# A change to a kernel

A Trainium2 kernel in raw Bass. Each change is traced through the code before it is run; then its result is given, and at the end why.

## The inputs

From the reference program:

~~~python
kernel_name = 'mk_audio_tower_d2_tok_aud1d768_r4_3c252b'
~~~

The reference program's inputs, by name, type and shape:

~~~text
x: float32 [8, 120000]
L0_tok_conv_w0: float32 [128, 1, 10]
L0_tok_ln_g0: float32 [128]
L0_tok_ln_b0: float32 [128]
L0_tok_conv_w1: float32 [128, 128, 3]
L0_tok_ln_g1: float32 [128]
L0_tok_ln_b1: float32 [128]
L0_tok_conv_w2: float32 [128, 128, 3]
L0_tok_ln_g2: float32 [128]
L0_tok_ln_b2: float32 [128]
L0_tok_conv_w3: float32 [128, 128, 3]
L0_tok_ln_g3: float32 [128]
L0_tok_ln_b3: float32 [128]
L0_tok_conv_w4: float32 [128, 128, 3]
L0_tok_ln_g4: float32 [128]
L0_tok_ln_b4: float32 [128]
L0_tok_conv_w5: float32 [128, 128, 2]
L0_tok_ln_g5: float32 [128]
L0_tok_ln_b5: float32 [128]
L0_tok_conv_w6: float32 [128, 128, 2]
L0_tok_ln_g6: float32 [128]
L0_tok_ln_b6: float32 [128]
L0_tok_fln_g: float32 [128]
L0_tok_fln_b: float32 [128]
L0_tok_proj_w: float32 [128, 192]
L0_tok_proj_b: float32 [192]
L0_attn_log_A_real: float32 [128]
L0_attn_A_imag: float32 [128]
L0_attn_B_re: float32 [128, 192]
L0_attn_B_im: float32 [128, 192]
L0_attn_C_re: float32 [192, 128]
L0_attn_C_im: float32 [192, 128]
L0_attn_D: float32 [192]
L0_attn_log_dt: float32 [128]
L0_ffn_gate_w: float32 [192, 4]
L0_ffn_gate_b: float32 [4]
L0_ffn_gate_center: float32 [4]
L0_ffn_w1: float32 [4, 192, 768]
L0_ffn_b1: float32 [4, 768]
L0_ffn_w2: float32 [4, 768, 192]
L0_ffn_b2: float32 [4, 192]
L1_attn_ln_g: float32 [192]
L1_attn_ln_b: float32 [192]
L1_attn_Wi: float32 [192, 384]
L1_attn_bi: float32 [384]
L1_attn_Wf_conv: float32 [192, 192, 3]
L1_attn_bf_conv: float32 [192]
L1_attn_af: float32 [192]
L1_attn_bf: float32 [192]
L1_attn_cf: float32 [192]
L1_attn_df: float32 [192]
L1_attn_Wb_conv: float32 [192, 192, 3]
L1_attn_bb_conv: float32 [192]
L1_attn_ab: float32 [192]
L1_attn_bb: float32 [192]
L1_attn_cb: float32 [192]
L1_attn_db: float32 [192]
L1_attn_Wo: float32 [192, 192]
L1_attn_bo: float32 [192]
L1_ffn_phi: float32 [64, 16, 192]
L1_ffn_ln_g: float32 [64, 192]
L1_ffn_ln_b: float32 [64, 192]
L1_ffn_w1: float32 [64, 192, 384]
L1_ffn_b1: float32 [64, 384]
L1_ffn_w2: float32 [64, 384, 192]
L1_ffn_b2: float32 [64, 192]
~~~

## The kernel

This version passes the check below. Parts that the changes do not touch are left out, as marked.

~~~python
import concourse.bass as bass
from concourse import mybir
from contextlib import ExitStack
F32 = mybir.dt.float32
BF16 = mybir.dt.bfloat16
I32 = mybir.dt.int32
ALU = mybir.AluOpType
ACT = mybir.ActivationFunctionType
AX = mybir.AxisListType
P = 128
B = 8
SAMPLES = 120000
C = 128
TAPS0, STRIDE0 = 10, 5
EPS = 1e-5
CHUNK = 4096
POS = CHUNK // P
WIN = STRIDE0 * (POS - 1) + TAPS0
HALF = POS // 2
WINH = STRIDE0 * (HALF - 1) + TAPS0
STEP = CHUNK * STRIDE0
CHUNKS = -(-B * SAMPLES // STEP)
PAIRS = POS // 2
PARTS = 6
ROWS = PARTS * TAPS0
SPLIT = [(0, 0), (0, 1), (1, 0), (0, 2), (2, 0), (1, 1)]
def view(ap, dims, offset=0):
    return bass.AP(ap.tensor, ap.offset + offset, [list(ap.ap[0])] + [list(d) for d in dims])
def bcast(ap, n):
    return bass.AP(ap.tensor, ap.offset, [list(d) for d in ap.ap] + [[0, n]])
# ... lines 31 to 36 stand in the diff
L0_END = {3: (0, 1)}
INPUT_OF = {1: 0, 2: 1, 3: 2, 4: 3}
EDGE, BLOCK = 4, P + 4
BLOCKS = {0: POS, 1: POS // 2, 2: POS // 4, 3: POS // 8}
# ... lines 41 to 53 left out
D = 192
# ... lines 55 to 59 left out
SEQ = TOK * TPB
TILES = B * TPB
N_EXPERT, HID = 4, 768
HC = HID // P
ROUTED = (B * SEQ + N_EXPERT * (P - 1)) // P
SOFT_E, SLOT, SOFT_H = 64, 16, 384
SLOTS = SOFT_E * SLOT
SC = SLOTS // P
# ... lines 68 to 76 left out
def setup(nc, T, S, io):
    with nc.Block() as block:
        @block.sync
        def _(sp):
# ... lines 81 to 87 stand in the diff
            for r in range(HALF):
                sp.dma_start(T["band"][STRIDE0 * r:STRIDE0 * r + TAPS0, TAPS0 * r:TAPS0 * (r + 1)],
                             T["gram"][:, :]).then_inc(S["band_loaded"], 16)
            sp.wait_ge(S["cols_loaded"], 16)
            sp.wait_ge(S["readout_loaded"], 16)
        @block.gpsimd
        def _(pool):
            pool.memset(T["ident"][:, :], 0.0).then_inc(S["ident_zero"], 1)
            pool.wait_ge(S["ident_zero"], 1)
            pool.affine_select(out=T["ident"][:, :], in_=T["ident"][:, :], compare_op=ALU.not_equal,
# ... lines 98 to 109 left out
        def _(dve):
# ... lines 111 to 128 left out
            dve.tensor_copy(T["w0c"][:, :], T["psT"][:, 0:TAPS0]).then_inc(S["w0c_copied"], 1)
            dve.wait_ge(S["gram_done"], 1)
            dve.tensor_copy(T["gram"][:, :], T["psT"][0:TAPS0, 16:16 + TAPS0]).then_inc(S["gram_ready"], 1)
# ... lines 132 to 148 left out
        def _(act):
            act.wait_ge(S["ident_ready"], 1)
            act.activation(T["identb"][:, :], T["ident"][:, :], ACT.Copy).then_inc(S["identb_ready"], 1)
            act.wait_ge(S["w0_split"], 1)
            act.wait_ge(S["pool_zero"], 1)
            for slot in range(2):
                for n, (_, part) in enumerate(SPLIT):
                    r = slot * ROWS + n * TAPS0
                    act.dma_start(T["w60"][r:r + TAPS0, slot, :], T["w0parts"][:, part, :])\
                        .then_inc(S["w60_loaded"], 16)
def x_chunk(io, c):
    return bass.AP(io["x"].tensor, io["x"].offset + c * STEP, [[STEP // P, P], [1, WIN]])
def stream(nc, T, S, io):
    lbuf = {0: T["l0"], 1: T["l1"], 2: T["l2"], 3: T["l3"]}
# ... lines 163 to 169 stand in the diff
        return GROUPS[g] + ((NG * j + g) % BANKS, g % 2, count(j, g), P * j)
    END = (CHUNKS + 1) * NG
    TAIL = [(4, 0, 0, 0, END + 1, P * CHUNKS), (3, 0, 1, 1, END + 2, 0), (4, 0, 0, 0, END + 3, P * (CHUNKS + 1))]
# ... lines 173 to 188 left out
    def products(pe, e, in_the_middle=None):
        layer, half, bank, _, _, _ = e
        src = lbuf[INPUT_OF[layer]]
        for t, m in enumerate(out_blocks(layer, half)):
            if t == 2 and in_the_middle:
                in_the_middle()
            for k in range(3):
                at = tap(layer, m, k)
                mm = pe.matmul(psY[bank][:, t * C:(t + 1) * C], src[:, at:at + P],
                               T["wt"][:, 3 * (layer - 1) + k, :], start=(k == 0), stop=(k == 2))
        mm.then_inc(S["conv_done"], 1)
    def transposes(pe, e):
# ... lines 201 to 203 left out
        for t in range(tiles(layer)):
            mm = pe.transpose(psT[:, t * P:(t + 1) * P], T["yn"][:, par, t * C:(t + 1) * C], T["ident"][:, :])
        mm.then_inc(S["turned"], 1)
# ... lines 207 to 213 stand in the diff
            q = 8 * half + n
            mm = pe.transpose(psPb[0:2 * ROWS, n * P:(n + 1) * P],
                              p60[:, 2 * q:2 * q + 2, :].rearrange("p a r -> p (a r)"), T["identb"][:, :])
# ... lines 217 to 227 stand in the diff
        for h in range(2):
            mm = pe.matmul(psPX[:, h * HALF * TAPS0:(h + 1) * HALF * TAPS0], T["xT"][0:WINH, h, :],
                           T["band"][0:WINH, :], start=True, stop=True)
        mm.then_inc(S["gram_applied"], 1)
    def layer0(pe, c, i):
        if i % 4 == 0:
            pe.wait_ge(S["patch_copied"], 2 * c + i // 4 + 1)
        if not isinstance(c, int) or 8 * c + i >= 2:
# ... lines 236 to 246 left out
    def gelu(act, e, carry=None):
# ... lines 248 to 251 left out
        if layer < 4 and BLOCKS[layer] - 1 in blocks:
            buf, at = lbuf[layer], block_at(layer, BLOCKS[layer] - 1)
# ... lines 254 to 263 left out
    def gelu0(act, c, i):
        act.wait_ge(S["l0_done"], 8 * c + i + 1)
        if i == 6:
            last = block_at(0, POS - 2)
            act.wait_ge(S["l0_ready"], 8 * c + i)
            act.activation(view(T["l0"][:, :], [[BLOCK, 2]], last - 1),
                           view(T["l0"][:, :], [[BLOCK, 2]], last + P - 1), ACT.Copy).then_inc(S["carried0"], 1)
# ... lines 271 to 275 left out
    def stats(dve, e):
# ... lines 277 to 282 left out
        dve.tensor_scalar(T["var"][:, par, 0:n], T["ss"][:, par, 0:n], 1.0 / C, EPS, ALU.mult, ALU.add)\
            .then_inc(S["var_ready"], 1)
    def normalise(dve, e):
        layer, _, bank, par, number, _ = e
        n = tiles(layer)
        dve.wait_ge(S["rstd_ready"], number)
        dve.wait_ge(S["turned"], number - 2)
        dve.tensor_tensor(T["yn"][:, par, 0:n * C].rearrange("p (t c) -> p t c", c=C),
                          psY[bank][:, 0:n * C].rearrange("p (t c) -> p t c", c=C),
                          bcast(T["rstd"][:, par, 0:n], C), ALU.mult).then_inc(S["normed"], 1)
    def copy_patches(dve, c, half):
        dve.wait_ge(S["patch_turned"], 2 * c + half + 1)
        if not (isinstance(c, int) and c == 0):
# ... lines 296 to 298 left out
    def copy_windows(dve, c):
        dve.wait_ge(S["window_turned"], c + 1)
        dve.tensor_copy(T["xT"][0:WINH, :, :].rearrange("r a p -> r (a p)"), psPX[0:WINH, 0:2 * P])\
            .then_inc(S["window_copied"], 1)
# ... lines 303 to 309 stand in the diff
        dve.wait_ge(S["zsum"], c + 1)
        dve.tensor_scalar(T["zvar"][:, :], T["zs"][:, :], 1.0 / C, EPS, ALU.mult, ALU.add)\
            .then_inc(S["zvar_ready"], 1)
    def split_patches(dve, c, part):
        def at(n):
            return p60[:, :, n * TAPS0:(n + 1) * TAPS0]
# ... lines 316 to 322 stand in the diff
                dve.wait_ge(S["patch_turned"], 2 * c)
            dve.tensor_copy(at(high[0]), T["scaled"][:, :, :]).then_inc(S["scaled_ready"], 1)
            dve.wait_ge(S["scaled_ready"], 5 * c + 2)
            dve.tensor_tensor(T["rest"][:, :, :], T["scaled"][:, :, :], at(high[0]), ALU.subtract)\
                .then_inc(S["scaled_ready"], 1)
            dve.wait_ge(S["scaled_ready"], 5 * c + 3)
            dve.tensor_copy(at(middle[0]), T["rest"][:, :, :]).then_inc(S["scaled_ready"], 1)
        else:
            dve.wait_ge(S["scaled_ready"], 5 * c + 4)
            dve.tensor_tensor(at(low[0]), T["rest"][:, :, :], at(middle[0]), ALU.subtract)
            for n in high[1:]:
                dve.tensor_copy(at(n), at(high[0]))
            dve.tensor_copy(at(middle[1]), at(middle[0])).then_inc(S["scaled_ready"], 1)
            dve.wait_ge(S["scaled_ready"], 5 * c + 5)
            dve.nop().then_inc(S["patch_ready"], 1)
    def root(pool, e):
        layer, _, _, par, number, _ = e
        n = tiles(layer)
        pool.wait_ge(S["var_ready"], number)
        pool.wait_ge(S["normed"], number - 2)
        pool.tensor_tensor(T["rstd"][:, par, 0:n], T["var"][:, par, 0:n], T["minus_half"][:, 0:n], ALU.pow)\
            .then_inc(S["rstd_ready"], 1)
    def patch_root(pool, c, part):
        pool.wait_ge(S["zvar_ready"], c + 1)
        s = slice(part * POS // 4, (part + 1) * POS // 4)
        pool.tensor_tensor(T["zrstd"][:, s], T["zvar"][:, s], T["minus_half"][:, 0:POS // 4], ALU.pow)\
            .then_inc(S["zrstd_ready"], 1)
    psQ = T["psQ"]
    seq, u, uA, uB = T["seq"], T["u"], T["uA"], T["uB"]
    cos, sin = T["cosT"][:, 0:LEN], T["sinT"][:, 0:LEN]
# ... lines 353 to 365 stand in the diff
        at = (L4_FIRST + k) // 2 + (2 * b + half) * SEQ + t * TOK
        return T["l4"][:, (L4_FIRST + k) % 2, at:at + TOK]
# ... lines 368 to 443 left out
    def pe_scores(pe, b):
        pe.wait_ge(S["vT_ready"], 2 * b + 2)
        for t in range(TPB):
            at, o = slice(t * TOK, (t + 1) * TOK), psQ[0:TOK, t * N_EXPERT:(t + 1) * N_EXPERT]
# ... lines 448 to 507 left out
    def act_copy_u(act, b, part):
        act.wait_ge(S["u_turned"], 2 * b + part + 1)
        act.activation((uA, uB)[part][:, 0:SEQ], psQ[:, 0:SEQ], ACT.Copy).then_inc(S["uT_ready"], 1)
    def act_copy_v(act, b, part):
        act.wait_ge(S["v_turned"], 2 * b + part + 1)
        act.activation((uA, uB)[part][:, 0:SEQ], psQ[:, 0:SEQ], ACT.Copy).then_inc(S["vT_ready"], 1)
# ... lines 514 to 544 left out
    def dve_normalise56(dve, b, i):
# ... lines 546 to 551 left out
        dve.tensor_tensor(T["yn5"][0:TOK, :].rearrange("p (t c) -> p t c", c=C),
                          psQ[0:TOK, 0:TPB * C].rearrange("p (t c) -> p t c", c=C),
                          bcast(T["rstd5"][0:TOK, 0:TPB], C), ALU.mult).then_inc(S["q_norm"], 1)
    def dve_norm_stats(dve, get):
# ... lines 556 to 561 left out
        dve.tensor_scalar(T["cvar"][0:TOK, 0:TPB], T["cmv"][0:TOK, :, 1], EPS, None, ALU.add).then_inc(S["cvar"], 1)
# ... lines 563 to 604 left out
    def dve_rotate_states(dve, b, part):
# ... lines 606 to 612 left out
        if part == 2:
            chain_link(dve.tensor_tensor(seq[:, 3, :], gr, sin, ALU.mult))
            dve.tensor_tensor(seq[:, 5, :], seq[:, 2, :], seq[:, 3, :], ALU.add).then_inc(S["x_ready"], 1)
# ... lines 616 to 630 left out
    def dve_scores(dve, b):
# ... lines 632 to 636 left out
        dve.tensor_tensor(T["z"][0:TOK, TPB * b:TPB * (b + 1), :], psQ[0:TOK, 0:TPB * E].rearrange("p (t e) -> p t e", e=E),
                          shift, ALU.add).then_inc(S["z_read"], 1)
# ... lines 639 to 710 left out
    def pool_add_gain(pool, b):
        pool.wait_ge(S["ssm_blink"], 2 * b + 1)
        hb = T["h"][0:TOK, TPB * b:TPB * (b + 1), :]
        pool.tensor_tensor(hb, hb, T["uD"][0:TOK, :, :], ALU.add).then_inc(S["ssm_blink"], 1)
# ... lines 715 to 730 left out
            pool_norm_root(pool, 3 * b + 2)
    with nc.Block() as block:
# ... lines 733 to 742 stand in the diff
                sp.dma_start(T[name][rows], io[name]).then_inc(S["small_loaded"], 16)
            sp.dma_start(T["mcol"][:, 0:15], io["mcol"]).then_inc(S["small_loaded"], 16)
            for name, n in (("rows", 3 * D), ("gate_row", 2 * N_EXPERT)):
# ... lines 746 to 752 stand in the diff
        @block.tensor
# ... lines 754 to 760 stand in the diff
            patch_transposes(pe, 0, 1)
            layer0s(pe, 0, range(8))
            for j in range(CHUNKS):
                for g in range(NG):
# ... lines 765 to 774 stand in the diff
                        patch_transposes(pe, j + 1, 1)
                    layer0s(pe, j + 1, L0_END.get(g, ()))
                    pe_chain(pe, *chain_at(j, g))
            transposes(pe, event(CHUNKS - 1, 6))
            transposes(pe, event(CHUNKS - 1, 7))
# ... lines 780 to 817 left out
        def _(dve):
            for name, n in (("normed", NG), ("turned", NG - LAG), ("h_ready", NG - LAG), ("summed", NG),
                            ("squared", NG), ("var_ready", NG), ("rstd_ready", NG), ("conv_done", NG), ("zz_done", 1)):
# ... lines 821 to 823 left out
            for c in range(2):
                copy_windows(dve, c)
# ... lines 826 to 848 stand in the diff
                    if g == 7:
                        split_patches(dve, j + 2, 1)
# ... lines 851 to 878 left out
def norm_stats(dve, T, S, link, k, get, width):
# ... lines 880 to 885 left out
    dve.tensor_scalar(T["nvar"][0:TOK, 0:TPB], T["mv"][0:TOK, :, 1], EPS, None, ALU.add).then_inc(S["nvar"], 1)
# ... lines 887 to 915 left out
def ssm_tables(dve, T, S):
# ... lines 917 to 944 left out
    dve.tensor_scalar(col["ay"], col["ay"], -1.0, TWO_PI / 4, ALU.mult, ALU.add).then_inc(S["ssm_angle"], 1)
# ... lines 946 to 997 left out
        mm = pe.transpose(pB[:, t * TOK:(t + 1) * TOK], src[0:TOK, b % 2, t, D2:D], T["ident"][0:TOK, 0:TOK])
    return mm
def gate(nc, T, S, io):
    ps = T["ps"]
    pR, pN = ps[3], ps[4]
    E = N_EXPERT
    with nc.Block() as block:
        @block.sync
        def _(sp):
            for name in ("upper", "steps"):
                sp.dma_start(T[name][:], io[name]).then_inc(S["weights_loaded"], 16)
            src = bass.AP(io["w1b"].tensor, D2 * N_EXPERT * HID, [[1, P], [P, N_EXPERT * HC], [1, 1]])
            sp.dma_start(T["b1T"][:, :].rearrange("p (n o) -> p n o", o=1), src, allow_slow_non_contiguous=True)\
                .then_inc(S["weights_loaded"], 16)
            sp.wait_ge(S["zero_ready"], 3)
            sp.dma_start(T["b2"][0:1, :], io["b2"]).then_inc(S["weights_loaded"], 16)
            src = bass.AP(T["zero"][:, :].tensor, 0, [[D, P], [0, ROUTED], [1, D]])
            sp.dma_start(io["sorted"].rearrange("(n p) d -> p n d", p=P), src).then_inc(S["cleared"], 16)
            sp.dma_start(T["phA"][:, :], io["phiA"]).then_inc(S["soft_loaded"], 16)
            sp.dma_start(T["phB"][HIGH, :], io["phiB"]).then_inc(S["soft_loaded"], 16)
            sp.dma_start(T["egA"][:, :, :], io["egA"]).then_inc(S["soft_loaded"], 16)
            sp.dma_start(T["egB"][:, :, :], io["egB"]).then_inc(S["soft_loaded"], 16)
# ... lines 1020 to 1027 stand in the diff
            pool.memset(T["w1b"][LOW, :, :], 0.0).then_inc(S["zero_ready"], 1)
            pool.memset(T["b2"][:, :], 0.0).then_inc(S["zero_ready"], 1)
            pool.memset(T["zero"][:, :], 0.0).then_inc(S["zero_ready"], 1)
            pool.memset(T["eB"][:, :, :], 0.0)
            pool.memset(T["one"][:, :], 1.0).then_inc(S["one_ready"], 1)
            pool.memset(T["phs"][:, 4 * SLOT:5 * SLOT], -0.5)
        @block.tensor
        def _(pe):
            pe.wait_ge(S["mask_ready"], 1)
            pe.wait_ge(S["weights_loaded"], 4 * 16)
# ... lines 1038 to 1046 left out
        def _(dve):
# ... lines 1048 to 1051 left out
            dve.tensor_tensor(z, z, bcast(top, E), ALU.subtract).then_inc(S["z_ready"], 1)
# ... lines 1053 to 1078 left out
            at = view(steps[:, TILES:TILES + ROUTED], [[1, ROUTED], [0, E - 1]])
# ... lines 1080 to 1093 left out
def routed_ffn(nc, T, S, io):
    ps = T["ps"]
    pH, pX, pO = (ps[0:2], ps[2:4]), (ps[4], ps[5]), (ps[6], ps[7])
# ... lines 1097 to 1103 left out
    with nc.Block() as block:
# ... lines 1105 to 1133 left out
        def _(pool):
# ... lines 1135 to 1138 left out
            for n, (_, rows) in enumerate(PHI):
                pool.wait_ge(S["phi_sum"], n + 1)
                s = T["phs"]
                pool.tensor_tensor(s[0:rows, (2 + n) * SLOT:(3 + n) * SLOT], s[0:rows, n * SLOT:(n + 1) * SLOT],
                                   s[0:rows, 4 * SLOT:5 * SLOT], ALU.pow).then_inc(S["phi_root"], 1)
        @block.tensor
        def _(pe):
            def turn_rows(i):
# ... lines 1147 to 1151 left out
                pe.transpose(pX[i % 2][:, P:2 * P], r[:, i, D2:D], T["ident"][:, :]).then_inc(S["rows_turned"], 1)
# ... lines 1153 to 1177 left out
            for i in range(ROUTED + 1):
# ... lines 1179 to 1181 left out
                    turn_rows(i + 1)
                if i >= 1:
# ... lines 1184 to 1189 stand in the diff
                e = act.value_load(T["expert"][0:1, i:i + 1], min_val=0, max_val=N_EXPERT - 1)
                for n in range(2):
                    act.wait_ge(S["hidden_done"], 2 * i + n + 1)
                    for c in range(HC // 2):
                        at = n * (HC // 2) + c
                        ins = act.activation(G[:, i % 2, at * P:(at + 1) * P], pH[i % 2][n][:, c * P:(c + 1) * P], ACT.Gelu,
                                             bias=T["b1T"][:, bass.ds(e * HC + at, 1)])
                    ins.then_inc(S["hidden"], 1)
        @block.vector
        def _(dve):
            def copy_rows(i):
# ... lines 1201 to 1203 left out
                dve.tensor_copy(eA[:, i % 2, :], pX[i % 2][:, 0:P])
                dve.tensor_copy(eB[D2:P, i % 2, :], pX[i % 2][D2:P, P:2 * P]).then_inc(S["rows_copied"], 1)
            def copy_out(i):
# ... lines 1207 to 1212 stand in the diff
                phi_link(dve.reduce_sum(s, sq[0:rows, :].rearrange("d (n p) -> d p n", p=SLOT), axis=AX.X))
                dve.tensor_scalar(s, s, 1e-6, None, ALU.add).then_inc(S["phi_sum"], 1)
            copy_rows(0)
            for i in range(ROUTED + 1):
                if i == ROUTED // 2:
                    for n, (name, rows) in enumerate(PHI):
                        dve.wait_ge(S["phi_root"], n + 1)
                        phi = T[name][:, :].rearrange("d (n p) -> d n p", p=SLOT)
                        root = view(T["phs"][0:rows, (2 + n) * SLOT:(3 + n) * SLOT], [[0, SOFT_E], [1, SLOT]])
# ... lines 1222 to 1227 left out
def two_way_scan(nc, T, S, io):
    ps = T["ps"]
    pA, pB, pX, pC, pO = ps[0], ps[1], [ps[2], ps[3]], [ps[4], ps[5], ps[6]], [ps[7], ps[1]]
# ... lines 1231 to 1235 left out
    with nc.Block() as block:
# ... lines 1237 to 1333 left out
        def _(dve):
            def norm(b):
# ... lines 1336 to 1340 left out
                at = lambda t: a[0:TOK, b % 2, t, :]
# ... lines 1342 to 1345 left out
                norm_apply(dve, T, at, lambda t: xh[0:TOK, 0, t, :]).then_inc(S["xh_ready"], 1)
            dve.wait_ge(S["sig"], 1)
            dve.tensor_scalar(three(LOGIT), three(LOGIT), 1.0, None, ALU.add).then_inc(S["sig"], 1)
# ... lines 1349 to 1392 left out
def dispatch(nc, T, S, io):
# ... lines 1394 to 1400 left out
        after = k - FIRST
# ... lines 1402 to 1404 left out
        after = max(k - FIRST, 0)
        return PAIRS_B * (after // SC) + min(after % SC, PAIRS_B)
    pX = ps[0:4]
# ... lines 1408 to 1411 left out
    with nc.Block() as block:
        @block.tensor
        def _(pe):
            def turn(b):
                pe.wait_ge(S["q_ready"], b + 1)
                if b >= 2:
                    pe.wait_ge(S["xs_read"], SC // 2 * (b - 1) - 2)
# ... lines 1419 to 1425 left out
            def logits(b, i):
# ... lines 1427 to 1430 left out
                if i == 0 and b >= 2:
                    pe.wait_ge(S["xs_read"], SC // 2 * (b - 1))
# ... lines 1433 to 1450 left out
            def slot_weights_turned(k, at):
                pe.wait_ge(S["edt_ready"], k + 1)
                if pairs_before(at) >= 1:
                    pe.wait_ge(S["ht_read"], 2 * pairs_before(at))
# ... lines 1455 to 1468 left out
            def slot_inputs(b, p):
# ... lines 1470 to 1476 left out
                mm.then_inc(S["xs_done"], 1)
            def slot_inputs_turned(k, chunks):
                p = k % PAIRS_B
                if k == 0:
                    pe.wait_ge(S["xs2_padded"], 1)
                pe.wait_ge(S["hat_ready"], k + 1)
# ... lines 1483 to 1488 left out
                mm.then_inc(S["ht_done"], 1)
# ... lines 1490 to 1515 left out
        def _(act):
            def copy_q(b):
                act.wait_ge(S["q_turned"], b + 1)
                act.activation(qA[:, b % 2, :], pQ[0][:, 0:SEQ], ACT.Copy).then_inc(S["qT_ready"], 1)
                act.activation(qB[:, b % 2, :], pQ[1][:, 0:SEQ], ACT.Copy).then_inc(S["qT_ready"], 1)
            def read_logits(b, t):
                k = TPB * b + t
                act.wait_ge(S["lg_max"], k + 1)
# ... lines 1524 to 1527 left out
                act.activation(L[0:TOK, b % 2, t, :], pL[t % 2][0:TOK, :], ACT.Copy).then_inc(S["lg_read"], 1)
# ... lines 1529 to 1531 left out
            def copy_slot_inputs(k):
                b, p = k // PAIRS_B, k % PAIRS_B
                act.wait_ge(S["ht_done"], k + 1)
                for name, r, at in (("H1", P, 0), ("H2", D2, 2 * P)):
# ... lines 1536 to 1543 stand in the diff
                    act.wait_ge(S["lt_max"], k + 1)
                    if k >= 3:
                        act.wait_ge(S["ed_turned"], k - 2)
                    act.activation(EDT[:, k % 3, 0:LEN], pT[k % 2][:, 0:LEN], ACT.Exp, bias=T["ltm"][:, k % 2:k % 2 + 1],
                                   accum_out=T["zd"][:, k:k + 1]).then_inc(S["edt_ready"], 1)
                    act.wait_ge(S["ect_turned"], k + 1)
                    half, place = c // (SC // 2), c % (SC // 2)
                    if place == 0 and b >= 1:
                        act.wait_ge(S[f"ect_stored{half}"], 16 * b)
                    act.activation(ECT[:, half, place, :], pC[:, 0:SEQ], ACT.Copy).then_inc(S["ect_read"], 1)
                if b + 1 < B and c in TILE_AT:
# ... lines 1555 to 1560 stand in the diff
        def _(sp):
            for b in range(B):
                for half in range(2):
# ... lines 1564 to 1570 left out
        def _(pool):
            norm_root(pool, T, S, 2 * B)
            pool.memset(T["xs2"][:, :, :, D:2 * P], 0.0).then_inc(S["xs2_padded"], 1)
            for b in range(B + 1):
                if b + 1 < B:
                    norm_root(pool, T, S, 2 * B + b + 1)
                if b >= 1:
                    pool.wait_ge(S["xvar"], b)
                    pool.tensor_tensor(T["xrstd"][:, :], T["xv"][:, :], T["minus_half"][:, 0:SC], ALU.pow)\
                        .then_inc(S["xroot"], 1)
        @block.vector
        def _(dve):
            def norm(b):
                link = Link(dve, S["soft_nlink"], 2, b)
                norm_stats(dve, T, S, link, 2 * B + b, lambda t: htile(T, b, t), D)
                norm_apply(dve, T, lambda t: htile(T, b, t), lambda t: q[0:TOK, b % 3, t, :]).then_inc(S["q_ready"], 1)
            def token_max(b, t):
                k = TPB * b + t
                dve.wait_ge(S["lg_done"], k + 1)
                if k >= 2:
                    dve.wait_ge(S["lg_read"], k - 1)
# ... lines 1592 to 1606 stand in the diff
                for c in range(SC):
                    ins = dve.bn_stats(T["xbn"][:, c, :], T["xs2"][:, c // 2, c % 2, 0:D])
                link(ins)
# ... lines 1610 to 1616 stand in the diff
                    c = 2 * p + cc
                    ins = dve.tensor_scalar(T["xs2"][:, p, cc, 0:D], T["xs2"][:, p, cc, 0:D], T["xmv"][:, c, 0:1],
                                            T["xrstd"][:, c:c + 1], ALU.subtract, ALU.mult)
                ins.then_inc(S["hat_ready"], 1)
# ... lines 1621 to 1623 left out
            def ed_read(k):
                b, c = k // SC, k % SC
                dve.wait_ge(S["ed_turned"], k + 1)
                if c == 0 and b >= 2:
                    dve.wait_ge(S["xs_done"], SC // 2 * (b - 1))
# ... lines 1629 to 1633 left out
            for k in range(STEPS + 2):
# ... lines 1635 to 1637 left out
                if k < STEPS:
# ... lines 1639 to 1641 left out
                    dve.tensor_reduce(T["ltm"][:, k % 2:k % 2 + 1], pT[k % 2][:, 0:LEN], AX.X, ALU.max, negate=True)\
                        .then_inc(S["lt_max"], 1)
                if k >= 2:
                    ed_read(k - 2)
                if c == 1 and b + 1 < B:
                    norm(b + 1)
# ... lines 1648 to 1661 stand in the diff
            dve.reciprocal(T["rzc"][0:TOK, :], T["zc"][0:TOK, :])
RING = 4
# ... lines 1664 to 1666 left out
def experts(nc, T, S, io):
# ... lines 1668 to 1670 left out
    n_rows = B * SLOT
    def load(sp, n, r):
        sp.dma_start(T["w12"][:, r, :], bass.AP(io["w12"].tensor, n * P * W, [[W, P], [1, W]]))\
            .then_inc(S[f"expert_loaded{r}"], 16)
        sp.dma_start(T["w1x"][:, r, :], bass.AP(io["w1x"].tensor, n * (D2 + 1) * SOFT_H, [[SOFT_H, D2 + 1], [1, SOFT_H]]))\
            .then_inc(S[f"expert_loaded{r}"], 16)
    with nc.Block() as block:
# ... lines 1678 to 1720 left out
        def _(act):
# ... lines 1722 to 1725 left out
            def copy(n, r, stored):
                act.wait_ge(S["expert_out"], n + 1)
                act.wait_ge(S[f"y_stored{r}"], stored)
                act.activation(T["ye"][:, r, :], pY[r % 2][:, 0:D], ACT.Copy).then_inc(S["expert_read"], 1)
# ... lines 1730 to 1761 left out
def combine(nc, T, S, io):
    pO = T["ps"][0:2]
    with nc.Block() as block:
# ... lines 1765 to 1785 left out
        def _(dve):
# ... lines 1787 to 1793 left out
            for b in range(B):
                if b + 1 < B:
                    bias(b + 1)
                for t in range(TPB):
# ... lines 1798 to 1802 left out
                    dve.scalar_tensor_tensor(out=T["o"][0:n, k % 4, :], in0=pO[k % 2][0:n, 0:D], scalar=T["rzc"][0:n, k:k + 1],
                                             in1=htile(T, b, t)[0:n], op0=ALU.mult, op1=ALU.add).then_inc(S["mix_out"], 1)
# ... lines 1805 to 1817 left out
def program(nc, io):
    with ExitStack() as ctx:
# ... lines 1820 to 1822 left out
        T, S, made = {}, {}, []
        pairs = [ctx.enter_context(nc.psum_tensor(f"banks{i}", [P, 1024], F32)) for i in range(4)]
        psum = [pairs[i // 2][:, i % 2 * 512:(i % 2 + 1) * 512] for i in range(8)]
        T["ps"], T["pairs"] = psum, pairs
        T["psY"], T["psQ"], T["psT"], T["psL"], T["psPX"] = psum[0:3], psum[3], psum[4], psum[5:7], psum[7]
        early_names = ("wt_loaded w0_loaded gram_ready band_loaded w0_split w60_loaded ident_zero identb_ready "
                       "pool_zero dve w0_centred wt_centred w0c_ready w0c_copied gram_done normed l0_ready "
                       "h_ready conv_done turned patch_ready zz_done patch_copied patch_turned window_turned "
                       "window_copied gram_applied l0_done summed squared carried0 carried1 carried2 carried3 "
                       "var_ready rstd_ready zsum zvar_ready zrstd_ready scaled_ready x_loaded cols_loaded "
                       "ident_ready ssm_exp ssm_r ssm_angle ssm_link rows_loaded small_loaded readout_loaded "
                       "q_conv q_sq q_sum q_var q_rstd q_norm q_turn q_out cvar croot chain_link tok_turned tok_normed tok_back "
                       "tok_affine tok_projected tok_out u_ready u_turned uT_ready ssm_in Bu_ready x_ready ssm_out y_ready "
                       "ssm_blink v_ready v_turned vT_ready scores_ready z_read").split()
        for name in early_names:
            S[name] = nc.alloc_semaphore(name=name)
        late_names = ("nvar nroot "
                     "weights_loaded mask_ready "
                     "z_ready ez_ready gate_link xh_ready xh_turned two_out "
# ... lines 1842 to 1848 stand in the diff
                      "zero_ready cleared one_ready scattered ranks_ready expert_ready rows_ready "
                       "routed_done routed_stored rows_copied rows_turned hidden hidden_done ffn_loaded0 ffn_loaded1 ffn_loaded2 ffn_loaded3 ffn_loaded4 ffn_loaded5 "
                       "routed_out mix_ahead0 mix_ahead1 mix_ahead2 gathered0 gathered1 gathered2 gathered3 gathered4 gathered5 gathered6 gathered7 routed_loaded0 "
                       "routed_loaded1 routed_loaded2 routed_loaded3 routed_loaded4").split()
        sb("ident", [P, P])
# ... lines 1854 to 1860 left out
        at = 0
# ... lines 1862 to 1868 left out
        with ExitStack() as weights:
# ... lines 1870 to 1896 left out
            with ExitStack() as conv:
# ... lines 1898 to 1906 left out
                with ExitStack() as early:
                    def se(name, shape, dt=F32):
                        sb(name, shape, dt, early)
                    se("identb", [P, P], BF16)
                    se("wmean", [P, 16])
                    se("w0T", [TAPS0, C])
                    se("w0mean", [TAPS0, 1])
                    se("w0parts", [TAPS0, 3, C], BF16)
                    se("w0rest", [TAPS0, C])
                    se("w0c", [P, TAPS0])
# ... lines 1917 to 1923 stand in the diff
                    se("zvar", [P, POS])
                    se("zrstd", [P, POS])
                    se("scaled", [P, POS, TAPS0])
                    se("rest", [P, POS, TAPS0])
                    se("p60", [P, POS, ROWS], BF16)
                    se("p60T", [2 * ROWS, PAIRS, P], BF16)
                    se("l0", [P, BLOCK * BLOCKS[0]])
                    se("l1", [P, BLOCK * BLOCKS[1]])
                    se("l2", [P, BLOCK * BLOCKS[2]])
                    se("l3", [P, BLOCK * BLOCKS[3]])
# ... lines 1934 to 2002 left out
        with ExitStack() as soft:
# ... lines 2004 to 2007 left out
            with ExitStack() as disp:
                def sd(name, shape, dt=F32):
                    sb(name, shape, dt, disp)
                sd("q", [TOK, 3, TPB, D])
                sd("qA", [P, 2, SEQ])
                sd("qB", [P, 2, SEQ])
                sd("L", [TOK, 2, TPB, SLOTS])
                sd("EC", [TOK, 2, TPB, SLOTS])
                sd("EDT", [P, 3, LEN])
                sd("ED", [TOK, 2, TPB, SLOTS])
                sd("ECT", [P, 2, SC // 2, SEQ])
# ... lines 2019 to 2025 stand in the diff
                sd("xv", [P, SC])
                sd("xrstd", [P, SC])
# ... lines 2028 to 2045 left out
def kernel(**inputs):
# ... lines 2047 to 2052 left out
    at, ff, tw = (lambda n, p=p: a[p + n] for p in ("L0_attn_", "L0_ffn_", "L1_attn_"))
# ... lines 2054 to 2099 left out
    io = {k: nc.dram_tensor("in_" + k, v.shape, mybir.dt.from_np(v.dtype), kind="ExternalInput").ap()
          for k, v in arrays.items()}
    io["out"] = nc.dram_tensor("out", [B, LEN, D], F32, kind="ExternalOutput").ap()
    for name in ("sorted", "routed"):
        io[name] = nc.dram_tensor(name, [ROUTED * P, D], F32, kind="Internal").ap()
    io["ect"] = nc.dram_tensor("ect", [B, P, SC, SEQ], F32, kind="Internal").ap()
    io["ys"] = nc.dram_tensor("ys", [B, SLOTS, D], F32, kind="Internal").ap()
# ... lines 2107 to 2109 left out
~~~

## The check

Each version is built for the chip and then run in the instruction-level simulator with its race detector on. The run must end, and the outputs must be finite and agree with the reference within bounds. A version can fail by a data race, a semaphore race, a deadlock, NaN or inf, wrong values, a read of memory that it has not written, or a refusal by the build. The simulator fills memory that was never written with NaN and refuses most reads of bytes that still belong to an earlier tile.

## Change 1, to the kernel above

~~~diff
--- before.py
+++ after.py
@@ -31,6 +31,7 @@
 GROUPS = [(1, 0), (1, 1), (1, 2), (1, 3), (4, 0), (3, 0), (2, 0), (2, 1)]
 NG = len(GROUPS)
 BANKS = 3
+XS_RING = 4
 LAG = 2
 L0_MIDDLE = {5: (3,), 6: (5,), 7: (7,)}
 L0_BEHIND = {4: (2,), 5: (4,), 6: (6,)}
@@ -81,7 +82,8 @@
             sp.dma_start(T["wt"][:, :, :], io["conv_w"]).then_inc(S["wt_loaded"], 16)
             sp.dma_start(T["w0T"][:, :], io["conv_w0"]).then_inc(S["w0_loaded"], 16)
             sp.dma_start(T["cols"][:, :], io["cols"]).then_inc(S["cols_loaded"], 16)
-            sp.dma_start(T["xs"][:, :], x_chunk(io, 0)).then_inc(S["x_loaded"], 16)
+            for c in range(XS_RING):
+                sp.dma_start(T["xs"][:, c, :], x_chunk(io, c)).then_inc(S["x_loaded"], 16)
             sp.dma_start(T["CT"][:, :, :], io["CT"]).then_inc(S["readout_loaded"], 16)
             sp.wait_ge(S["gram_ready"], 1)
             sp.wait_ge(S["pool_zero"], 1)
@@ -163,7 +165,8 @@
     psY, psT, psL, psPX = T["psY"], T["psT"], T["psL"], T["psPX"]
     psPb = psPX[:, :].bitcast(BF16)
     xs, p60, p60T = T["xs"], T["p60"], T["p60T"]
-    patches = view(xs[:, :], [[STRIDE0, POS], [1, TAPS0]])
+    def patches(c):
+        return view(xs[:, c % XS_RING, :], [[STRIDE0, POS], [1, TAPS0]])
     def count(j, g):
         return (j + 1) * NG + g + 1
     def event(j, g):
@@ -207,7 +210,7 @@
     def patch_transposes(pe, c, half):
         pe.wait_ge(S["patch_ready"], c + 1)
         if half == 0:
-            pe.wait_ge(S["zz_done"], c + 3)
+            pe.wait_ge(S["zz_done"], max(c + 3, 4))
         else:
             pe.wait_ge(S["patch_copied"], 2 * c + 1)
         for n in range(8):
@@ -217,11 +220,13 @@
         mm.then_inc(S["patch_turned"], 1)
     def window_transposes(pe, c):
         pe.wait_ge(S["x_loaded"], 16 * (c + 1))
-        if not (isinstance(c, int) and c < 2):
+        if c >= 1:
+            pe.wait_ge(S["zz_done"], c + 1)
+        if c >= 3:
             pe.wait_ge(S["patch_copied"], 2 * (c - 1))
         for h in range(2):
             at = h * STRIDE0 * HALF
-            mm = pe.transpose(psPX[0:WINH, h * P:(h + 1) * P], xs[:, at:at + WINH], T["ident"][:, :])
+            mm = pe.transpose(psPX[0:WINH, h * P:(h + 1) * P], xs[:, c % XS_RING, at:at + WINH], T["ident"][:, :])
         mm.then_inc(S["window_turned"], 1)
     def gram_product(pe, c):
         pe.wait_ge(S["window_copied"], c + 1)
@@ -303,7 +308,7 @@
     def patch_squares(dve, c):
         dve.wait_ge(S["gram_applied"], c + 1)
         dve.tensor_tensor(T["zz"][:, :, :], psPX[:, 0:POS * TAPS0].rearrange("p (a k) -> p a k", k=TAPS0),
-                          patches, ALU.mult).then_inc(S["zz_done"], 1)
+                          patches(c), ALU.mult).then_inc(S["zz_done"], 1)
     def patch_stats(dve, c):
         dve.wait_ge(S["zz_done"], c + 2)
         dve.reduce_sum(T["zs"][:, :], T["zz"][:, :, :], axis=AX.X).then_inc(S["zsum"], 1)
@@ -316,7 +321,7 @@
         high, middle, low = ([n for n, (a, _) in enumerate(SPLIT) if a == want] for want in range(3))
         if part == 0:
             dve.wait_ge(S["zrstd_ready"], 4 * (c + 1))
-            dve.tensor_tensor(T["scaled"][:, :, :], patches, bcast(T["zrstd"][:, :], TAPS0), ALU.mult)\
+            dve.tensor_tensor(T["scaled"][:, :, :], patches(c), bcast(T["zrstd"][:, :], TAPS0), ALU.mult)\
                 .then_inc(S["scaled_ready"], 1)
             dve.wait_ge(S["scaled_ready"], 5 * c + 1)
             if not (isinstance(c, int) and c == 0):
@@ -353,13 +358,16 @@
     decay = view(T["sv"][:, 2:3], [[0, LEN]])
     chain_link = Link(None, S["chain_link"])
     CHAIN = 33
+    STEP_AT = [0, 1, -1, 2, 3, 4, -1, 5, 6, 7, -1, 8, 9, 10, -1, 11, 12, 13, 14, 15, -1, -1, 16, 17, 18, 19, 20, 21, 22, 23, 24, 25,
+               -1, -1, 26, 27, 28, 29, -1, 30, 31, 32] + 6 * [-1]
     FIRST_OF, PERIOD = 8, 6
     LEFT = NG * (CHUNKS - FIRST_OF - PERIOD * (B - 2))
     FUNCTION_AT = {(0, 0): 0, (0, 2): 1, (0, 7): 2}
     def chain_at(j, g):
         if j < FIRST_OF:
             return 0, -1
-        return (j - FIRST_OF) // PERIOD, NG * ((j - FIRST_OF) % PERIOD) + g
+        b, place = (j - FIRST_OF) // PERIOD, NG * ((j - FIRST_OF) % PERIOD) + g
+        return b, (STEP_AT[place] if b < B - 2 else place)
     def last_column_of(b):
         return END + 3 if b == B - 1 else count(FIRST_OF - 1 + PERIOD * b, 4)
     def five(b, half, t, k):
@@ -733,10 +741,8 @@
         @block.sync
         def _(sp):
             def load(c):
-                sp.wait_ge(S["scaled_ready"], 5 * c - 4)
-                sp.dma_start(xs[:, :], x_chunk(io, c)).then_inc(S["x_loaded"], 16)
-            load(1)
-            load(2)
+                sp.wait_ge(S["scaled_ready"], 5 * (c - XS_RING) + 1)
+                sp.dma_start(xs[:, c % XS_RING, :], x_chunk(io, c)).then_inc(S["x_loaded"], 16)
             for name in ("proj_w", "BTa", "gate_wa", "Wia", "Wca", "Wcb", "Woa", "Wob", "lncol"):
                 sp.dma_start(T[name][:], io[name]).then_inc(S["small_loaded"], 16)
             for name, rows in (("BTb", HIGH), ("gate_wb", HIGH), ("Wib", HIGH), ("Wcc", HIGH)):
@@ -746,7 +752,8 @@
                 src = bass.AP(io[name].tensor, 0, [[0, TOK], [1, n]])
                 sp.dma_start(view(T[name][:], [[1, n]]), src).then_inc(S["rows_loaded"], 16)
             for j in range(CHUNKS):
-                load(j + 3)
+                if XS_RING <= j + 3:
+                    load(j + 3)
             sp.wait_ge(S["x_loaded"], 16 * (CHUNKS + 3))
             sp.wait_ge(S["small_loaded"], 16 * 14)
             sp.wait_ge(S["rows_loaded"], 16 * 2)
@@ -754,7 +761,7 @@
         def _(pe):
             pe.wait_ge(S["w60_loaded"], 16 * 2 * PARTS)
             pe.wait_ge(S["band_loaded"], 16 * HALF)
-            for c in range(2):
+            for c in range(3):
                 window_transposes(pe, c)
                 gram_product(pe, c)
             patch_transposes(pe, 0, 0)
@@ -765,10 +772,10 @@
                     conv(pe, j, g)
                     layer0s(pe, j + 1, L0_BEHIND.get(g, ()))
                     transposes(pe, event(j if g >= LAG else j - 1, (g - LAG) % NG))
-                    if g == 0:
-                        window_transposes(pe, j + 2)
-                    if g == 1:
-                        gram_product(pe, j + 2)
+                    if g == 5 and j + 3 < CHUNKS + 2:
+                        window_transposes(pe, j + 3)
+                    if g == 7 and j + 3 < CHUNKS + 2:
+                        gram_product(pe, j + 3)
                     if g == 2:
                         patch_transposes(pe, j + 1, 0)
                     if g == 3:
@@ -826,23 +833,25 @@
                 patch_squares(dve, c)
                 patch_stats(dve, c)
                 if c == 1:
+                    copy_windows(dve, 2)
+                    patch_squares(dve, 2)
                     copy_patches(dve, 0, 0)
                     copy_patches(dve, 0, 1)
                 split_patches(dve, c, 0)
                 split_patches(dve, c, 1)
             for j in range(CHUNKS):
                 for g in range(NG):
-                    if g == 0:
-                        copy_windows(dve, j + 2)
+                    if g == 6 and j + 3 < CHUNKS + 2:
+                        copy_windows(dve, j + 3)
                     stats(dve, event(j, g))
-                    if g == 1:
+                    if g == 0 and 1 <= j and j + 2 < CHUNKS + 2:
                         patch_squares(dve, j + 2)
                     if g == 2:
                         copy_patches(dve, j + 1, 0)
                     if g == 3:
                         copy_patches(dve, j + 1, 1)
                     normalise(dve, event(j, g))
-                    if g == 1:
+                    if g == 1 and j + 2 < CHUNKS + 2:
                         patch_stats(dve, j + 2)
                     if g == 6:
                         split_patches(dve, j + 2, 0)
@@ -1020,8 +1029,6 @@
             for m in range(P // SLOT):
                 src = bass.AP(io["soft_b2"].tensor, m * D, [[0, SLOT], [P // SLOT * D, SC], [1, D]])
                 sp.dma_start(T["b2s"][m * SLOT:(m + 1) * SLOT, :, :], src).then_inc(S["soft_loaded"], 16)
-            sp.wait_ge(S["weights_loaded"], 4 * 16)
-            sp.wait_ge(S["soft_loaded"], 16 * (4 + P // SLOT))
         @block.gpsimd
         def _(pool):
             pool.memset(T["phB"][LOW], 0.0)
@@ -1184,6 +1191,7 @@
                     down(i - 1)
         @block.scalar
         def _(act):
+            act.wait_ge(S["weights_loaded"], 4 * 16)
             for i in range(ROUTED):
                 if i >= 2:
                     act.wait_ge(S["routed_out"], i - 1)
@@ -1207,6 +1215,7 @@
                 dve.wait_ge(S["routed_out"], i + 1)
                 dve.tensor_copy(r[:, i, :], pO[i % 2][:, 0:D]).then_inc(S["routed_done"], 1)
             phi_link = Link(dve, S["phi_link"])
+            dve.wait_ge(S["soft_loaded"], 16 * (4 + P // SLOT))
             for n, (name, rows) in enumerate(PHI):
                 phi, sq, s = T[name], T["phq"], T["phs"][0:rows, n * SLOT:(n + 1) * SLOT]
                 phi_link(dve.tensor_tensor(sq[0:rows, :], phi[:, :], phi[:, :], ALU.mult))
@@ -1536,8 +1545,19 @@
                     act.activation(view(T[name][:, :], [[P, 2 * P // SLOT], [1, SLOT]], 2 * p * (P // SLOT) * P + b * SLOT),
                                    pE[0:r, at:at + 2 * P].rearrange("d (n s) -> d n s", s=SLOT), ACT.Copy)\
                         .then_inc(S["ht_read"], 1)
+            def read_slot_inputs(b, pairs):
+                for p in pairs:
+                    if b >= 1 and p == 0:
+                        act.wait_ge(S["ht_done"], SC // 2 * b)
+                    act.wait_ge(S["xs_done"], SC // 2 * b + p + 1)
+                    act.activation(T["xs2"][:, p, :, 0:D], pX[p][:, 0:2 * D].rearrange("s (c d) -> s c d", d=D), ACT.Copy)\
+                        .then_inc(S["xs_read"], 1)
             for k in range(STEPS + 2):
                 b, c = k // SC, k % SC
+                if b >= 1 and c == 2:
+                    read_slot_inputs(b - 1, (0, 1))
+                if b >= 1 and c == 3:
+                    read_slot_inputs(b - 1, (2, 3))
                 if b + 1 < B and c == 3:
                     copy_q(b + 1)
                 if k < STEPS:
@@ -1555,6 +1575,7 @@
                     read_logits(b + 1, TILE_AT[c])
                 if pair_at(k) is not None:
                     copy_slot_inputs(pair_at(k))
+            read_slot_inputs(B - 1, range(SC // 2))
             for k in range(pairs_before(STEPS + 2), PAIRS_B * B):
                 copy_slot_inputs(k)
         @block.sync
@@ -1592,15 +1613,8 @@
                 dve.tensor_reduce(T["lgm"][0:TOK, k % 2:k % 2 + 1], pL[t % 2][0:TOK, :], AX.X, ALU.max, negate=True)\
                     .then_inc(S["lg_max"], 1)
             def slot_sums(b):
-                dve.reciprocal(T["rzd"][:, 0:SC], T["zd"][:, SC * b:SC * (b + 1)]).then_inc(S["rzd_ready"], 1)
-                dve.wait_ge(S["rzd_ready"], b + 1)
-                if b >= 1:
-                    dve.wait_ge(S["ht_done"], SC // 2 * b)
-            def read_slot_inputs(b, pairs):
-                for p in pairs:
-                    dve.wait_ge(S["xs_done"], SC // 2 * b + p + 1)
-                    dve.tensor_tensor(T["xs2"][:, p, :, 0:D], pX[p][:, 0:2 * D].rearrange("s (c d) -> s c d", d=D),
-                                      bcast(T["rzd"][:, 2 * p:2 * p + 2], D), ALU.mult).then_inc(S["xs_read"], 1)
+                zd = T["zd"][:, SC * b:SC * (b + 1)]
+                dve.tensor_tensor(T["zd2"][:, 0:SC], zd, zd, ALU.mult).then_inc(S["zd2_ready"], 1)
             def slot_input_stats(b):
                 link = Link(dve, S["xs_link"], 2, b)
                 dve.wait_ge(S["xs_read"], SC // 2 * (b + 1))
@@ -1610,7 +1624,9 @@
                 for c in range(SC):
                     ins = dve.bn_aggr(T["xmv"][:, c, :], T["xbn"][:, c, :])
                 link(ins)
-                dve.tensor_scalar(T["xv"][:, :], T["xmv"][:, :, 1], EPS, None, ALU.add).then_inc(S["xvar"], 1)
+                dve.wait_ge(S["zd2_ready"], b + 1)
+                dve.scalar_tensor_tensor(out=T["xv"][:, :], in0=T["zd2"][:, :], scalar=EPS, in1=T["xmv"][:, :, 1],
+                                         op0=ALU.mult, op1=ALU.add).then_inc(S["xvar"], 1)
             def normalise_slot_inputs(b, p):
                 dve.wait_ge(S["xroot"], b + 1)
                 for cc in range(2):
@@ -1648,14 +1664,11 @@
                 if b >= 1:
                     if c == 2:
                         slot_sums(b - 1)
-                        read_slot_inputs(b - 1, (0, 1))
                     if c == 3:
-                        read_slot_inputs(b - 1, (2, 3))
                         slot_input_stats(b - 1)
                     if 4 <= c < 4 + PAIRS_B:
                         normalise_slot_inputs(b - 1, c - 4)
             slot_sums(B - 1)
-            read_slot_inputs(B - 1, range(SC // 2))
             slot_input_stats(B - 1)
             for p in range(SC // 2):
                 normalise_slot_inputs(B - 1, p)
@@ -1842,7 +1855,7 @@
                      "n_ready proj_read proj_done conv_read conv2_done y2_ready two_done two_nlink two_link "
                      "sig phi_link phi_sum phi_root q_ready lg_read q_turned qT_ready "
                      "lg_done xs_read edt_ready lt_done ht_read ed_read ed_turned ect_read ect_turned xs_done "
-                     "hat_ready xs2_padded ht_done lg_max lt_max ect_stored0 ect_stored1 xvar xroot soft_nlink rzd_ready "
+                     "hat_ready xs2_padded ht_done lg_max lt_max ect_stored0 ect_stored1 xvar xroot soft_nlink zd2_ready "
                      "xs_link expert_out slots_ready expert_hid expert_act expert_read y_stored0 y_stored1 y_stored2 y_stored3 "
                      "soft_loaded mixed mix_out stored0 stored1 stored2 stored3 yb_ready mix_loaded0 mix_loaded1 mix_loaded2 expert_loaded0 "
                      "expert_loaded1 expert_loaded2 expert_loaded3 expert_loaded4 expert_loaded5 expert_loaded6 expert_loaded7 "
@@ -1917,7 +1930,7 @@
                     se("gram", [TAPS0, TAPS0])
                     se("band", [WINH, HALF * TAPS0])
                     se("w60", [2 * ROWS, 2, C], BF16)
-                    se("xs", [P, WIN])
+                    se("xs", [P, XS_RING, WIN])
                     se("xT", [WINH, 2, P])
                     se("zz", [P, POS, TAPS0])
                     se("zs", [P, POS])
@@ -2019,7 +2032,7 @@
                 sd("lgm", [TOK, 2])
                 sd("ltm", [P, 2])
                 sd("zd", [P, SC * B])
-                sd("rzd", [P, SC])
+                sd("zd2", [P, SC])
                 sd("xs2", [P, SC // 2, 2, 2 * P])
                 sd("xbn", [P, SC, 6])
                 sd("xmv", [P, SC, 2])
~~~

### Trace

1. The hunks, in order.
- `XS_RING = 4`. Setup issues four x loads into `xs[:, c, :]`, each `+16` on `x_loaded`.
- `patches(c)` indexes the ring. `patch_transposes` waits `max(c + 3, 4)` on `zz_done`. `window_transposes` gets a `zz_done` wait and a later `patch_copied` wait. All of these use bank `psPX`.
- `patch_squares` and `split_patches` read `patches(c)`.
- `STEP_AT` spreads the chain steps.
- `load(c)` waits `5 * (c - XS_RING) + 1` on `scaled_ready`; loads 1 and 2 leave the stream.
- PE runs window and gram for three chunks first, then at g=5 and g=7. DVE copies windows at g=6 and squares at g=0.
- The waits at the end of gate's sync move to ACT (`weights_loaded`) and DVE (`soft_loaded`) in `routed_ffn`.
- Dispatch: `read_slot_inputs` moves to ACT as a plain copy. `rzd` becomes `zd2`, and eps is scaled by it.
- `xs` becomes `[P, 4, WIN]`.

2. Load counts. `CHUNKS` = ceil(960000/20480) = 47. Setup loads chunks 0..3. The loop loads j+3 for j=1..46, chunks 4..49. That is 50 loads, and the tail waits for 16*50. The last chunk loaded is 49, as before, so the DRAM range does not grow. `xs` grows by 3*165*4 = 1980 bytes per partition; the total cannot be formed from the printed lines.

3. Can a load overwrite a slot still being read? Chunk 4 goes to slot 0 after `scaled_ready` >= 1. That increment belongs to the multiply reading `patches(0)`. The window transpose and the squares of chunk 0 precede it through `window_turned`, `gram_applied` and `zz_done`. Chunk 49 waits for 226, the first increment of chunk 45. Slot reuse closes.

4. Bank `psPX`, prologue. PE writes window 0 and gram 0; window 1 then waits `zz_done` >= 2. That counter starts at 1 (the `("zz_done",1)` entry), so squares(0) gives 2. Window 2 waits for 3, which is squares(1). Patch transposes of chunk 0 wait for 4, which is squares(2). Every overwrite follows the last reader.

5. Bank `psPX`, loop. At j=0, g=5, window 3 waits `x_loaded` 64, `zz_done` 4 and `patch_copied` 4, so both halves of chunks 0 and 1 have been copied. Copy 3 is at g=6, gram 3 at g=7, squares(3) at j=1, g=0. Patch transposes of chunk 2 at j=1, g=2 wait `zz_done` >= 5, which squares(3) reaches. At j=45 the last window is 48. At j=46 squares(48) gives 50, and patch transposes of chunk 47 ask for 50. The counts close with no cycle in the printed order.

6. `zz` and `xT` on DVE. Does squares(2) overwrite `zz` while stats(1) reads it? `patch_stats` waits `zsum` >= c+1 before going on, so that read is complete. Copy of window 3 follows squares(2), which waited `gram_applied` >= 3, so `xT` is free.

7. `x_loaded`. The earlier code issued load(1) only after `scaled_ready` >= 1, which follows PE's wait for 16. Load(2) waited for 6, and so on, so a single DMA was in flight on this semaphore at each partial wait. Now setup runs:
`for c in range(XS_RING): sp.dma_start(T["xs"][:, c, :], x_chunk(io, c)).then_inc(S["x_loaded"], 16)`
No wait stands between the four. The printed setup waits after them name `gram_ready`, `pool_zero`, `cols_loaded` and `readout_loaded`, not `x_loaded`. The first printed consumer is `pe.wait_ge(S["x_loaded"], 16 * (c + 1))`, with c=0 asking for 16 of the 64 units.

8. Can the wait for 16 pass on other DMAs' increments? The Trainium skill's DMA page says each SDMA engine posts its own +1 once its share has landed, that completion is not FIFO per issuing engine, and that two DMAs in flight sharing one semaphore let a partial wait pass before the earlier one has fully landed. It asks for one semaphore per in-flight slot. Here, if nothing orders the four loads before the wait, 15 increments from chunk 0 and one from chunk 1 reach 16 with part of slot 0 still pending. Program order on SP does not close it. The band DMAs make chunk 0 likely to have landed by then, but time is not an ordering edge. Whether left-out setup lines order it is not shown.

9. Does the steady state repeat it? load(7), at j=4, waits `scaled_ready` >= 16, the first increment of chunk 3. That proves `x_loaded` reached 64. Loads 4, 5 and 6 can still be in flight, yet PE's wait for 80 is meant for chunk 4 alone. The same ambiguity recurs for later chunks.

10. `STEP_AT` has 32 entries in its first line, then 10, then 6 of -1: 48 = NG*PERIOD, carrying 0..32, which is 33 = `CHAIN`. Value -1 was already returned for j < 8. The dispatcher's body is left out, so nothing is concluded on it.

11. Gate waits. `b1T` is used by ACT after its new 64 wait. PE in gate already waits 64, and the phi reads on DVE follow `soft_loaded` 16*12, the full total (4 plus 8). These are total waits, so they have no ambiguity of the step 7 kind.

12. Dispatch values. Normalising x/zd with eps equals normalising x with eps*zd^2, so `zd2*EPS + var` is right. ACT writes `xs2` after `xs_done` and, for b >= 1 at p=0, after `ht_done` >= 4b, so the previous batch has been transposed. DVE statistics wait `xs_read` >= 4(b+1). `zd2` is awaited before its read, and its overwrite in the next batch follows the `xroot` wait. The operands are SBUF for DVE and PSUM to SBUF for ACT, both legal. No fault is found here.

13. Weighing. The ring's data reuse and the `psPX` handoffs close by count. The unclosed place is `x_loaded`: unordered DMAs on one semaphore with partial waits. It is met by PE's first wait in the stream, before any other candidate. The ambiguous increments are the root; a stale read of `xs` slot 0 would be their consequence. The forecast is a semaphore race at `x_loaded`.

Verdict before the run: it fails with a semaphore race (chance of passing: 10 in 100).

### Result

The version failed with a semaphore race.

~~~text
SemaphoreRace: PE (I-681) waits for semaphore $140 x_loaded >= 80, which can be met by SP (I-187) (incremented it to 80) and also by SP (I-191) (incremented it to 112): on hardware the wait may pass after either.
~~~

## Trying a fix

Step 9 found it: PE I-681 asks `x_loaded` >= 80 for chunk 4, and both I-187 (to 80) and I-191 (to 112) can meet it. Each ring slot needs its own semaphore, in setup as well. Delaying loads would give up the ring.

~~~diff
--- before.py
+++ after.py
@@ -84,5 +84,5 @@
             sp.dma_start(T["cols"][:, :], io["cols"]).then_inc(S["cols_loaded"], 16)
             for c in range(XS_RING):
-                sp.dma_start(T["xs"][:, c, :], x_chunk(io, c)).then_inc(S["x_loaded"], 16)
+                sp.dma_start(T["xs"][:, c, :], x_chunk(io, c)).then_inc(S[f"x_loaded{c}"], 16)
             sp.dma_start(T["CT"][:, :, :], io["CT"]).then_inc(S["readout_loaded"], 16)
             sp.wait_ge(S["gram_ready"], 1)
@@ -220,5 +220,5 @@
         mm.then_inc(S["patch_turned"], 1)
     def window_transposes(pe, c):
-        pe.wait_ge(S["x_loaded"], 16 * (c + 1))
+        pe.wait_ge(S[f"x_loaded{c % XS_RING}"], 16 * (c // XS_RING + 1))
         if c >= 1:
             pe.wait_ge(S["zz_done"], c + 1)
@@ -743,5 +743,5 @@
             def load(c):
                 sp.wait_ge(S["scaled_ready"], 5 * (c - XS_RING) + 1)
-                sp.dma_start(xs[:, c % XS_RING, :], x_chunk(io, c)).then_inc(S["x_loaded"], 16)
+                sp.dma_start(xs[:, c % XS_RING, :], x_chunk(io, c)).then_inc(S[f"x_loaded{c % XS_RING}"], 16)
             for name in ("proj_w", "BTa", "gate_wa", "Wia", "Wca", "Wcb", "Woa", "Wob", "lncol"):
                 sp.dma_start(T[name][:], io[name]).then_inc(S["small_loaded"], 16)
@@ -755,5 +755,6 @@
                 if XS_RING <= j + 3:
                     load(j + 3)
-            sp.wait_ge(S["x_loaded"], 16 * (CHUNKS + 3))
+            for r in range(XS_RING):
+                sp.wait_ge(S[f"x_loaded{r}"], 16 * ((CHUNKS + 3 - r + XS_RING - 1) // XS_RING))
             sp.wait_ge(S["small_loaded"], 16 * 14)
             sp.wait_ge(S["rows_loaded"], 16 * 2)
@@ -1843,5 +1844,5 @@
                        "h_ready conv_done turned patch_ready zz_done patch_copied patch_turned window_turned "
                        "window_copied gram_applied l0_done summed squared carried0 carried1 carried2 carried3 "
-                       "var_ready rstd_ready zsum zvar_ready zrstd_ready scaled_ready x_loaded cols_loaded "
+                       "var_ready rstd_ready zsum zvar_ready zrstd_ready scaled_ready x_loaded0 x_loaded1 x_loaded2 x_loaded3 cols_loaded "
                        "ident_ready ssm_exp ssm_r ssm_angle ssm_link rows_loaded small_loaded readout_loaded "
                        "q_conv q_sq q_sum q_var q_rstd q_norm q_turn q_out cvar croot chain_link tok_turned tok_normed tok_back "
~~~

Load c + 4 follows `scaled_ready` >= 5c + 1, hence PE's wait for chunk c through `gram_applied`, `zz_done` and `zrstd_ready`. So each slot's semaphore has one load in flight. The final counts are 13, 13, 12 and 12 loads, 50 in all. Risks are three more semaphores, a left-out use of the old name, and a second fault in the dispatch move to ACT, whose PE order is left out. Chance of passing: 77 in 100.

The patched version passed the check.

The run confirms the patch, though the patched version was not run on a chip. It cures the fault: PE's wait can count only its own slot's load, and all four prefetches stay. No overlap is given up. The setup loads and the final waits use the four semaphores too; the old final wait asked for the full total and was not at fault. The dispatch move to ACT passed with the rest, but no run tested it alone. The try is too strict where it says that each slot needs its own semaphore and that delaying loads would give up the ring. SP could also wait for each load's full count before it issues the next, and the loads could still run ahead of PE; that version was not run.

## Why change 1 failed

The rule that decides is in the message and in the Trainium skill's DMA page: DMAs in flight that share a semaphore can fill a partial wait between them. Before the change, the gate `5 * c - 4` on `scaled_ready` let load c out only after PE's wait on load c - 1. After it, the load of chunk 6, which takes the count to 112, waits only for `scaled_ready` >= 11, the first increment of chunk 2. Its increments are therefore ordered neither after PE's wait for 80 nor after the increments of chunk 4's load.

By that page a chip can be harmed: PE may transpose a slot partly stale. That was not run.

The trace in hindsight. The forecast of a semaphore race was right. Steps 7 and 8 found the shared semaphore, and step 9 named the reported wait; its load gates recount correctly. Step 13 is false where it says the fault "is met by PE's first wait in the stream": the message names the fifth, c=4. The run did not report the wait for 16 over the four setup loads. Steps 2 and 10 left the space total and the chain dispatcher open; the patched version passes with both unchanged, which settles them for the check.

To carry over. When a single buffer becomes a ring of DMA prefetches, list which loads can be outstanding at each partial wait on their semaphore. If a load that the wait is not meant to count is ordered neither after the wait nor after the increments it counts, add such an order or give each slot its own semaphore. With one semaphore per slot, check that a slot's next load is ordered after the wait on its previous one or after that load's full count.
